# A change to a kernel

A Trainium2 kernel in raw Bass. Each change is traced through the code before it is run; then its result is given, and at the end why.

## The inputs

From the reference program:

~~~python
kernel_name = 'mk_recurrent_d1_jaxref_r8_bffde0'
_drawn_inputs = setup_inputs
def setup_inputs(seed: int=0):
    np.random.seed(seed)
    _w = jnp.asarray
    def _L0_attn_setup():
        import jax, jax.numpy as jnp
        import numpy as np
        from jax.scipy.special import logsumexp
        B, L, E = (2, 128, 128)
        H, D = (8, 64)
        N_ITERS = 20
        key = jax.random.key(seed)
        ks = jax.random.split(key, 5)
        s_in = 1.0 / np.sqrt(E)
        s_out = 1.0 / np.sqrt(H * D)
        return {'x': jax.random.normal(ks[0], (B, L, E), jnp.float32), 'Wq': jax.random.normal(ks[1], (E, H * D), jnp.float32) * s_in, 'bq': jnp.zeros((H * D,), jnp.float32), 'Wk': jax.random.normal(ks[2], (E, H * D), jnp.float32) * s_in, 'bk': jnp.zeros((H * D,), jnp.float32), 'Wv': jax.random.normal(ks[3], (E, H * D), jnp.float32) * s_in, 'bv': jnp.zeros((H * D,), jnp.float32), 'Wo': jax.random.normal(ks[4], (H * D, E), jnp.float32) * s_out, 'bo': jnp.zeros((E,), jnp.float32)}
    _L0_attn_in = _L0_attn_setup()
    def _L0_ffn_setup():
        import jax, jax.numpy as jnp
        import numpy as np
        B, N, D = (4, 256, 128)
        SPARSITY = 0.01
        key = jax.random.key(seed)
        k1, k2, k3 = jax.random.split(key, 3)
        x = jax.random.normal(k1, (B, N, D), dtype=jnp.float32)
        spatial = jax.random.normal(k2, (D, D), dtype=jnp.float32) * 0.02
        freq = jnp.fft.fft(spatial, axis=-1)
        k = int(D * SPARSITY)
        mag = jnp.abs(freq)
        kth = jax.lax.top_k(mag, k)[0][:, -1:]
        w_sparse = jnp.where(mag >= kth, freq, 0.0 + 0j)
        bias = jax.random.normal(k3, (D,), dtype=jnp.float32) * 0.01
        return {'x': x, 'w_freq_real': jnp.real(w_sparse).astype(jnp.float32), 'w_freq_imag': jnp.imag(w_sparse).astype(jnp.float32), 'bias': bias}
    _L0_ffn_in = _L0_ffn_setup()
    _d = {'L0_attn_x': _L0_attn_in['x'], 'L0_attn_Wq': _L0_attn_in['Wq'], 'L0_attn_bq': _L0_attn_in['bq'], 'L0_attn_Wk': _L0_attn_in['Wk'], 'L0_attn_bk': _L0_attn_in['bk'], 'L0_attn_Wv': _L0_attn_in['Wv'], 'L0_attn_bv': _L0_attn_in['bv'], 'L0_attn_Wo': _L0_attn_in['Wo'], 'L0_attn_bo': _L0_attn_in['bo'], 'L0_ffn_w_freq_real': _L0_ffn_in['w_freq_real'], 'L0_ffn_w_freq_imag': _L0_ffn_in['w_freq_imag'], 'L0_ffn_bias': _L0_ffn_in['bias']}
    _x0 = _d['L0_attn_x']
    _d['L0_attn_x'] = jax.random.normal(jax.random.fold_in(jax.random.key(seed), 1), (2, 1024, 128), dtype=_x0.dtype)
    del _x0
    return _d
def setup_inputs(seed=0):
    import zlib
    import numpy as np
    out = dict(_drawn_inputs(seed))
    spreads = {'L0_attn_bq': (0.0, 0.8),
     'L0_attn_bk': (0.0, 0.8),
     'L0_attn_bv': (0.0, 0.342),
     'L0_attn_bo': (0.0, 0.351)}
    factors = {'L0_ffn_bias': 8.0}
    for name, (base, spread) in spreads.items():
        noise = np.random.default_rng([zlib.crc32(name.encode()), seed]).standard_normal(out[name].shape)
        drawn = base * np.exp(spread * noise) if base else spread * noise
        out[name] = jnp.asarray(drawn.astype(out[name].dtype))
    for name, factor in factors.items():
        out[name] = (out[name] * factor).astype(out[name].dtype)
    return out
~~~

## The kernel

This version passes the check below. Parts that the changes do not touch are left out, as marked.

~~~python
from contextlib import ExitStack
import math
import concourse.bass as bass
from concourse import mybir
F32 = mybir.dt.float32
F16 = mybir.dt.float16
BF16 = mybir.dt.bfloat16
ACT = mybir.ActivationFunctionType
ALU = mybir.AluOpType
AX = mybir.AxisListType
P = 128
B, L, E = 2, 1024, 128
H, D = 8, 64
NT = L // P
NM = B * H
ITERS = 20
HALF = ITERS // 2
EPS = 1e-5
SCALE = 1.0 / math.sqrt(D)
SHIFT = 14 * math.log(2.0)
G = 4
GW = P // G
HALF_L = L // 2
A_ROW = D
def high_halves(ap):
    return ap.bitcast(BF16)[:, 1::2]
def gated_sinkhorn_attention(nc, a, q_hi, q_lo, k_hi, k_lo, v_dram, o_dram, g_dram, out):
    with ExitStack() as ctx:
        def sb(name, shape, dt=F32):
            return ctx.enter_context(nc.sbuf_tensor(name, shape, dt))
        def sem(name):
            return ctx.enter_context(nc.semaphore(name))
        k_jp = [sb(f"k_jp{s}", [P, NT, 2, L], F16) for s in range(3)]
        k_ip = [sb(f"k_ip{s}", [P, 2, NT, L], F16) for s in range(3)]
        q_main, q_ext = sb("q_main", [P, L], F16), sb("q_ext", [P, L], F16)
# ... lines 36 to 42 left out
        ps_mv = {r: ctx.enter_context(nc.psum_tensor(f"ps_{r}", [P, 512], F32)) for r in "XY"}
        ps_log = [ctx.enter_context(nc.psum_tensor(f"ps_log{i}", [P, 2, 512], F32)) for i in range(2)]
        ps_row = ctx.enter_context(nc.psum_tensor("ps_row", [P, 2, 512], F32))
# ... lines 46 to 52 left out
        row_ps, row_ready = sem("row_ps"), sem("row_ready")
# ... lines 54 to 59 left out
        x_in, c_in, w_in = [sem(f"x_in{b}") for b in range(B)], sem("c_in"), sem("w_in")
        const_ready, ln_step, var_ready, std_ready = sem("const_ready"), sem("ln_step"), sem("var_ready"), sem("std_ready")
        w_mm, w_hi, w_out = sem("w_mm"), sem("w_hi"), sem("w_out")
        stored_first, stored, stored_v = sem("stored_first"), sem("stored"), [sem(f"stored_v{b}") for b in range(B)]
        sig_done, g_done = sem("sig_done"), sem("g_done")
        e_in, e_ident = sem("e_in"), sem("e_ident")
        e_turned, e_copied = sem("e_turned"), sem("e_copied")
        e_mm, e_read = sem("e_mm"), sem("e_read")
        e_step, e_out, e_written = sem("e_step"), sem("e_out"), sem("e_written")
        block = ctx.enter_context(nc.Block())
        def o_stage(s):
            return k_ip[s][:, 0, 0, :].bitcast(F32)
        def k_stage(s, buf):
            width = P // 2
            at = (NT - 2 + buf) * width
            return k_ip[s][:, :, :, :].rearrange("p h t n -> p (h t) n").bitcast(F32)[:, :, at:at + width]
        def flat(k, dt=F32):
            names = "p t h n -> p (t h n)"
            return k[:, :, :, :].rearrange(names).bitcast(dt) if dt != F16 else k[:, :, :, :].rearrange(names)
        T = B * NT
        taken = [0]
        def piece(n):
            taken[0] += n
            return flat(k_ip[2])[:, taken[0] - n:taken[0]]
        i_x = flat(k_jp[0])[:, 0:T * E].rearrange("p (t e) -> p t e", e=E)
        i_sq = flat(k_jp[0])[:, T * E:2 * T * E].rearrange("p (t e) -> p t e", e=E)
        i_hl = {n: flat(k, F16).rearrange("p (h c t) -> p h c t", h=2, c=H // 2) for n, k in (("q", k_jp[1]), ("k", k_ip[1]))}
        i_v = flat(k_jp[2])[:, 0:NT * H * D].rearrange("p (t n) -> p t n", t=NT)
        i_y = flat(k_jp[2])[:, NT * H * D:NT * H * D + T * E].rearrange("p (t e) -> p t e", e=E)
        i_sig = flat(k_jp[2])[:, NT * H * D + T * E:NT * H * D + 2 * T * E].rearrange("p (t e) -> p t e", e=E)
        i_xT = piece(B * L)
        i_w = {n: piece(H * D) for n in "qkv"}
        i_b = {"q": piece(H // 2), "k": piece(H // 2), "v": piece(H * D), "gate": piece(E)}
        w_re, w_im, d_cos, d_sin, neg_sin, a_re, a_im, gate_map, i_id = (piece(P) for _ in range(9))
        mean, var, rstd = piece(T), piece(T), piece(T)
        eps = piece(1)
        def qk(pair, b):
            return [("qk", n, pair, 2 * b + c) for n in "qk" for c in range(2)]
        FIRST = [("turn", 0), ("turn", 1)] + qk(0, 0)
        LATER = [("turn", 2), ("turn", 3)] + [i for pair in range(1, H // 2) for i in qk(pair, 0)] + \
                [("fourier", 0), ("fourier", 1), ("fourier", 2)] + [("gate", c) for c in range(T // 4)] + \
                [i for pair in range(H // 2) for i in qk(pair, 1)] + [("v", t) for t in range(T)]
        ITEMS = FIRST + LATER
        GATE_DONE = ITEMS.index(("gate", T // 4 - 1))
        PER_SLOT = -(-len(LATER) // (2 * NT))
        def items_after(n):
            first = len(FIRST) + n * PER_SLOT
            return range(first, min(first + PER_SLOT, len(ITEMS)))
        def item_bank(i):
            return ps_mv["XY"[i % 2]]
        N_STORED = 16 * (2 * (B * H - 2) + 1)
# ... lines 111 to 117 left out
        UNITS = [[(t, c) for c in range(4)] for t in range(NT)] + [[(t, c) for c in range(3)] for t in range(NT, 2 * NT)] + \
                [[(t + i, 3) for i in range(4)] for t in (NT, NT + 4)]
        GROUP = [u // 4 for u in range(2 * NT)] + [4, 5]
        EARLY = 2 * NT
        def o_view(R):
            if isinstance(R, int) and R - 2 >= STORED:
                h = R - 2 - H
                return e_o[:, NT:2 * NT, h * D:(h + 1) * D]
            return None
        def vec3(s, side):
            return vec[s, side][:, :].rearrange("p (t c) -> p t c", c=3)
        def maxima(s, t):
            return vec3(slot(s + 1), "v")[:, t, 1]
        def vec_bf(s, side):
            return vec[s, side][:, :].bitcast(BF16).rearrange("p (t c two) -> p t c two", c=3, two=2)[:, :, :, 1]
        def slot(m_mod):
            return m_mod % 3
        def count(role, R, it, half):
            first = 2 * HALF * (R - 1) if role == "X" else 2 * HALF * R
            return first + 2 * it + half
        def role_slot(role, s):
            return slot(s + 2) if role == "X" else slot(s)
        def wait(eng, semaphore, value):
            if not isinstance(value, int) or value > 0:
                eng.wait_ge(semaphore, value)
        def rounds(eng, one_round):
            one_round(0, 0, False, True, True, False)
            one_round(1, 1, True, True, True, False)
            with eng.Fori(0, 4) as t:
                for c in range(3):
                    one_round(t * 3 + (2 + c), (2 + c) % 3, True, True, True, True)
            one_round(14, 14 % 3, True, True, True, True)
            one_round(15, 0, True, True, False, True)
            one_round(16, 1, True, False, False, True)
            one_round(17, 2, False, False, False, True)
        @block.tensor
        def _(pe):
# ... lines 155 to 180 left out
            def row_logits(m, t, buf):
                pe.wait_ge(qk_in, 96 * (m + 1))
                wait(pe, lo_done, NT * m)
                wait(pe, rows_done, NT * m + t - 1)
                for f in range(2):
                    last = nc.tensor.matmul(ps_log[buf][:, f, :], q_main[0:D, bass.ts(t, P)],
                                            k_main[0:D, f * HALF_L:(f + 1) * HALF_L], start=True, stop=True)
                last.then_inc(log_ready, 1)
            def column_logits(m, t, buf):
                pe.wait_ge(row_ready, m + 1)
                wait(pe, lo_done, NT * m + t - 1)
                for f in range(2):
                    cols = slice(f * HALF_L, (f + 1) * HALF_L)
                    nc.tensor.matmul(ps_log[buf][:, f, :], k_main[:, bass.ts(t, P)], q_main[:, cols], start=True, stop=False)
                    last = nc.tensor.matmul(ps_log[buf][:, f, :], k_ext[0:A_ROW + 1, bass.ts(t, P)], q_ext[0:A_ROW + 1, cols],
                                            start=False, stop=True)
                last.then_inc(log_ready, 1)
            def shifts_as_row(m):
                pe.wait_ge(neg_ready, (NT + 1) * m + 1)
                for t in range(NT):
                    last = nc.tensor.matmul(ps_row[A_ROW:A_ROW + 1, t // 4, (t % 4) * P:(t % 4 + 1) * P], neg_max[:, t:t + 1],
                                            ident[:, :], start=True, stop=True)
                last.then_inc(row_ps, 1)
# ... lines 204 to 228 left out
            def heads_times_wo(u):
                c_out = GROUP[u]
                pe.wait_ge(e_copied, u + 1)
                if c_out >= 2:
                    pe.wait_ge(e_read, c_out - 1)
                for i, (t, c) in enumerate(UNITS[u]):
                    alone = u >= EARLY
                    last = nc.tensor.matmul(ps_log[1][:, c_out % 2, (t % 4) * P:(t % 4 + 1) * P], e_oT[:, u % 2, i * P:(i + 1) * P],
                                            e_wo[:, c, :], start=(alone or i == 0), stop=(alone or i == len(UNITS[u]) - 1))
                last.then_inc(e_mm, 1)
            def input_item(i):
                bank, item = item_bank(i), ITEMS[i]
                if i >= 2:
                    pe.wait_ge(w_out, i - 1)
                if item[0] == "turn":
                    pe.wait_ge(ln_step, LN_STEPS[item[1] // 2])
                    for j in range(4):
                        last = nc.tensor.transpose(bank[:, j * P:(j + 1) * P], i_x[:, 4 * item[1] + j, :], i_id)
                elif item[0] == "qk":
                    _, n, pair, c = item
                    if i - 1 == ITEMS.index(("turn", c)) + 0 or i < len(FIRST):
                        pe.wait_ge(w_out, min(i, ITEMS.index(("turn", c)) + 1))
                    last = nc.tensor.matmul(bank[:, :], i_w[n][:, pair * P:(pair + 1) * P], i_xT[:, c * 512:(c + 1) * 512], start=True, stop=True)
                elif item[0] == "fourier":
                    if item[1] == 2:
                        pe.wait_ge(w_out, i)
                    first, second = ((w_re, d_cos), (w_im, d_sin)), ((w_im, d_cos), (w_re, neg_sin))
                    (l0, r0), (l1, r1) = (first, second, ((a_re, d_cos), (a_im, neg_sin)))[item[1]]
                    nc.tensor.matmul(bank[:, 0:P], l0, r0, start=True, stop=False)
                    last = nc.tensor.matmul(bank[:, 0:P], l1, r1, start=False, stop=True)
                elif item[0] == "gate":
                    if item[1] == 0:
                        pe.wait_ge(w_out, i)
                    for j in range(4):
                        t = 4 * item[1] + j
                        last = nc.tensor.matmul(bank[:, j * P:(j + 1) * P], i_xT[:, t * P:(t + 1) * P], gate_map, start=True, stop=True)
                else:
                    t = item[1]
                    last = nc.tensor.matmul(bank[:, :], i_xT[:, t * P:(t + 1) * P], i_w["v"], start=True, stop=True)
                last.then_inc(w_mm, 1)
            pe.wait_ge(const_ready, 4)
            for i in range(len(FIRST)):
                if i == 2:
                    pe.wait_ge(w_in, 16 * 7)
# ... lines 273 to 284 left out
            def one_round(R, s, has_x, has_y, builds, finishes):
                m = R + 1
                def step(it, after=lambda slot_no: None):
                    for half in range(2):
                        if has_x:
                            product("X", R, s, it, half)
                        after(2 * half)
                        if has_y:
                            product("Y", R, s, it, half)
                        after(2 * half + 1)
                def between(it, n):
                    at = 4 * it + n
                    if finishes and at in VALUES_AT:
                        values(R, s, VALUES_AT.index(at))
                    if builds and at in ROWS_AT:
                        for t in (0, 1):
                            row_logits(m, 2 * ROWS_AT.index(at) + t, t)
                    if builds and at == SHIFT_AT:
                        shifts_as_row(m)
                for it in range(BUILD_IT):
                    step(it, lambda n: between(it, n))
                if builds:
                    with pe.Fori(0, NT // 2) as i:
                        for j in range(2):
                            step(i * 2 + (BUILD_IT + j), lambda n: column_logits(m, i * 2 + j, j) if n == 0 else None)
                elif has_y:
                    with pe.Fori(BUILD_IT, HALF) as it:
                        step(it)
                elif has_x:
                    def output_unit(it, n):
                        if n % 2 == 0:
                            u = 2 * (it - BUILD_IT) + n // 2
                            turn_heads(u)
                            if u:
                                heads_times_wo(u - 1)
                    for it in range(BUILD_IT, HALF):
                        step(it, lambda n: output_unit(it, n))
                    heads_times_wo(EARLY - 1)
# ... lines 323 to 328 left out
        def _(dve):
            nc.vector.memset(k_ext[A_ROW:A_ROW + 1, :], 1.0).then_inc(init, 1)
            def split(s, side, semaphore, n):
                v, bf = vec3(s, side), vec_bf(s, side)
                nc.vector.tensor_tensor(v[:, :, 1], v[:, :, 0], bf[:, :, 0], ALU.subtract).then_inc(semaphore, 1)
                dve.wait_ge(semaphore, n + 1)
                return nc.vector.tensor_tensor(v[:, :, 2], v[:, :, 1], bf[:, :, 1], ALU.subtract)
# ... lines 336 to 355 left out
            def row_max(m, s, t, buf):
                dve.wait_ge(log_ready, 2 * NT * m + t + 1)
                nc.vector.reduce_max(maxima(s, bass.ds(t, 1)), ps_log[buf][:, :, :], axis=AX.XY).then_inc(rows_done, 1)
            def negate_rows(m, s):
                dve.wait_ge(rows_done, NT * m + NT)
                nc.vector.tensor_scalar(neg_max[:, :], maxima(s, slice(None)), -1.0, None, ALU.mult).then_inc(neg_ready, 1)
            def column_max(m, s, t, buf):
                col = bass.ts(t, 1)
                dve.wait_ge(log_ready, 2 * NT * m + NT + t + 1)
                nc.vector.reduce_max(maxima(s, col), ps_log[buf][:, :, :], axis=AX.XY).then_inc(max_step, 1)
                dve.wait_ge(max_step, NT * m + t + 1)
                nc.vector.tensor_scalar(neg_max[:, col], maxima(s, col), -1.0, None, ALU.mult).then_inc(neg_ready, 1)
                dve.wait_ge(neg_ready, (NT + 1) * m + t + 2)
                nc.vector.tensor_scalar(maxima(s, col), neg_max[:, col], SCALE, SHIFT, ALU.mult, ALU.add).then_inc(bias_ready, 1)
            def sum_values(R, s, c):
                o = o_stage(slot(s + 1)).rearrange("p (t d) -> p t d", d=D)
                dve.wait_ge(av_mm, 4 * (R - 2) + c + 1)
                nc.vector.reduce_sum(o[:, 2 * c:2 * c + 2, :],
                                     ps_row[:, c % 2, 0:6 * D].rearrange("p (i c d) -> p i d c", i=2, c=3),
                                     axis=AX.X).then_inc(av_sum, 1)
            e_steps = [0]
            def output_group(c):
                tiles = slice(4 * (c if c < 4 else c - 2), 4 * (c if c < 4 else c - 2) + 4)
                y = e_y[:, tiles, :]
                dve.wait_ge(e_mm, 4 * (c + 1) if c < 4 else EARLY + c - 3)
                more = e_bo.unsqueeze(1).broadcast_to([P, 4, E]) if c < 4 else y
                nc.vector.tensor_tensor(y, ps_log[1][:, c % 2, :].rearrange("p (t e) -> p t e", t=4), more, ALU.add).then_inc(e_read, 1)
                if c in (2, 3):
                    return
                dve.wait_ge(e_read, c + 1)
                e_steps[0] += 1
                nc.vector.tensor_tensor(y, y, e_g[:, tiles, :], ALU.mult).then_inc(e_step, 1)
                dve.wait_ge(e_step, e_steps[0])
                nc.vector.tensor_tensor(y, y, e_x[:, tiles, :], ALU.add).then_inc(e_out, 1)
            def one_round(R, s, has_x, has_y, builds, finishes):
                m = R + 1
                def step(it, after=lambda slot_no: None):
                    for half in range(2):
                        if has_x:
                            factor("X", R, s, it, half)
                        after(2 * half)
                        if has_y:
                            factor("Y", R, s, it, half)
                        after(2 * half + 1)
                def between(it, n):
                    at = 4 * it + n
                    if finishes and at in VALUES_AT:
                        sum_values(R, s, VALUES_AT.index(at))
                    if builds and at in ROWS_AT:
                        for t in (0, 1):
                            row_max(m, s, 2 * ROWS_AT.index(at) + t, t)
                        if at == ROWS_AT[-1]:
                            negate_rows(m, s)
                    if finishes and at == SHIFT_AT:
                        dve.wait_ge(o_ready, R - 1)
                for it in range(BUILD_IT):
                    step(it, lambda n: between(it, n))
                if builds:
                    with dve.Fori(0, NT // 2) as i:
                        for j in range(2):
                            step(i * 2 + (BUILD_IT + j), lambda n: column_max(m, s, i * 2 + j, j) if n == 0 else None)
                    dve.wait_ge(v0_exp, m + 1)
                    split(slot(s + 1), "v", v0_step, m).then_inc(v0_ready, 1)
                elif has_y:
                    with dve.Fori(BUILD_IT, HALF) as it:
                        step(it)
                elif has_x:
                    for it in range(BUILD_IT, HALF):
                        step(it, lambda n: output_group((it - BUILD_IT) // 2 - 1) if n == 0 and it > BUILD_IT and it % 2 == 0 else None)
                    output_group(3)
            steps = [0]
            def then(ins):
                steps[0] += 1
                ins.then_inc(ln_step, 1)
                dve.wait_ge(ln_step, steps[0])
            def over_tokens(ap, b):
                return ap[:, b * NT:(b + 1) * NT].unsqueeze(2).broadcast_to([P, NT, E])
            def variances(b):
                part = slice(b * NT, (b + 1) * NT)
                then(nc.vector.reduce_sum(mean[:, part], i_x[:, part, :], axis=AX.X))
                then(nc.vector.tensor_scalar(mean[:, part], mean[:, part], 1.0 / E, None, ALU.mult))
                then(nc.vector.tensor_tensor(i_x[:, part, :], i_x[:, part, :], over_tokens(mean, b), ALU.subtract))
                then(nc.vector.tensor_tensor(i_sq[:, part, :], i_x[:, part, :], i_x[:, part, :], ALU.mult))
                nc.vector.reduce_sum(var[:, part], i_sq[:, part, :], axis=AX.X).then_inc(var_ready, 1)
            def normalise(b):
                part = slice(b * NT, (b + 1) * NT)
                dve.wait_ge(std_ready, b + 1)
                then(nc.vector.reciprocal(rstd[:, part], var[:, part]))
                then(nc.vector.tensor_tensor(i_x[:, part, :], i_x[:, part, :], over_tokens(rstd, b), ALU.mult))
            def input_item(i):
                bank, item = item_bank(i), ITEMS[i]
                dve.wait_ge(w_mm, i + 1)
                if item[0] == "turn":
                    ins = nc.vector.tensor_copy(i_xT[:, item[1] * 512:(item[1] + 1) * 512], bank[:, :])
                elif item[0] == "qk":
                    _, n, pair, c = item
                    part = i_hl[n][:, :, pair, c * 512:(c + 1) * 512]
                    dve.wait_ge(w_hi, sum(it[0] == "qk" for it in ITEMS[:i + 1]))
                    ins = nc.vector.scalar_tensor_tensor(part[:, 1], bank[:, :], i_b[n][:, pair:pair + 1], part[:, 0], ALU.add, ALU.subtract)
                elif item[0] == "fourier":
                    ins = nc.vector.tensor_scalar((a_re, a_im, gate_map)[item[1]], bank[:, 0:P], (1.0, 1.0, 1.0 / E)[item[1]], None, ALU.mult)
                elif item[0] == "gate":
                    ins = nc.vector.tensor_tensor(i_y[:, 4 * item[1]:4 * item[1] + 4, :], bank[:, :].rearrange("p (t e) -> p t e", t=4),
                                                  i_b["gate"].unsqueeze(1).broadcast_to([P, 4, E]), ALU.add)
                else:
                    t = item[1]
                    if t == NT:
                        dve.wait_ge(stored_v[0], 16 * NT)
                    ins = nc.vector.tensor_tensor(i_v[:, t % NT, :], bank[:, :], i_b["v"], ALU.add)
                ins.then_inc(w_out, 1)
            dve.wait_ge(x_in[0], 16)
            variances(0)
            normalise(0)
            dve.wait_ge(x_in[1], 16)
            variances(1)
            dve.wait_ge(w_in, 16 * 7)
            for i in range(len(FIRST)):
                input_item(i)
            normalise(1)
            assert steps[0] == LN_STEPS[1]
            for t in range(NT):
                row_max(0, 2, t, t % 2)
                for i in items_after(t):
                    input_item(i)
            negate_rows(0, 2)
            for t in range(NT):
# ... lines 482 to 486 left out
            dve.wait_ge(sig_done, 1)
            nc.vector.tensor_tensor(i_y, i_y, i_sig, ALU.mult).then_inc(g_done, 1)
            rounds(dve, one_round)
            output_group(4)
            output_group(5)
        @block.scalar
        def _(act):
            def exponentials(m, s, t, buf):
                k = k_jp[slot(s + 1)]
                logits = ps_log[buf][:, :, :].rearrange("p f n -> p (f n)")
                bias = maxima(s, bass.ds(t, 1))
                wait(act, lo_done, NT * m + t - 1)
                act.wait_ge(bias_ready, NT * m + t + 1)
                nc.scalar.activation(k[:, bass.ds(t, 1), 0, :], logits.unsqueeze(1), ACT.Exp, bias=bias, scale=SCALE).then_inc(exp_done, 1)
                nc.scalar.activation(k_stage(slot(s + 1), buf), logits.rearrange("p (b n) -> p b n", b=2 * NT), ACT.Exp, bias=bias,
                                     scale=SCALE).then_inc(exp_done, 1)
            def row_to_operand(m):
                act.wait_ge(row_ps, m + 1)
                nc.scalar.activation(q_ext[A_ROW:A_ROW + 1, :], ps_row[A_ROW:A_ROW + 1, :, :].rearrange("p f n -> p (f n)"), ACT.Copy)\
                    .then_inc(row_ready, 1)
            def starting_v(m, s):
                nc.scalar.activation(vec3(slot(s + 1), "v")[:, :, 0], neg_max[:, :], ACT.Exp, scale=-SCALE).then_inc(v0_exp, 1)
            def copy_unit(u):
                act.wait_ge(e_turned, u + 1)
                if u >= 2:
                    act.wait_ge(e_mm, u - 1)
                width = len(UNITS[u]) * P
                nc.scalar.activation(e_oT[:, u % 2, 0:width], ps_log[0][:, u % 2, 0:width], ACT.Copy).then_inc(e_copied, 1)
            def input_item(i):
                if ITEMS[i][0] == "qk":
                    _, n, pair, c = ITEMS[i]
                    act.wait_ge(w_mm, i + 1)
                    nc.scalar.activation(i_hl[n][:, 0, pair, c * 512:(c + 1) * 512], item_bank(i)[:, :], ACT.Identity,
                                         bias=i_b[n][:, pair:pair + 1]).then_inc(w_hi, 1)
            act.wait_ge(const_ready, 1)
            for b in range(B):
                part = slice(b * NT, (b + 1) * NT)
                act.wait_ge(var_ready, b + 1)
                nc.scalar.activation(var[:, part], var[:, part], ACT.Sqrt, bias=eps, scale=1.0 / E).then_inc(std_ready, 1)
            act.wait_ge(w_in, 16 * 7)
            for i in range(len(FIRST)):
                input_item(i)
            for t in range(NT):
                for i in items_after(t):
                    input_item(i)
            row_to_operand(0)
            for t in range(NT):
                exponentials(0, 2, t, t % 2)
                for i in items_after(NT + t):
                    input_item(i)
            starting_v(0, 2)
            act.wait_ge(w_out, GATE_DONE + 1)
            nc.scalar.activation(i_sig, i_y, ACT.Sigmoid).then_inc(sig_done, 1)
            def one_round(R, s, has_x, has_y, builds, finishes):
                m = R + 1
                if finishes:
                    for c in range(2):
                        act.wait_ge(w_step, 2 * (R - 2) + c + 1)
                        nc.scalar.activation(vals_bf[:, c, :], vals[:, :], ACT.Copy).then_inc(w_copied, 1)
                if not builds:
                    if has_x and not has_y:
                        for u in range(EARLY):
                            copy_unit(u)
                    return
                row_to_operand(m)
                if isinstance(R, int) and R == 0:
                    act.wait_ge(stored, N_STORED)
                wait(act, av_mm, 4 * (m - 2) if not isinstance(m, int) or m >= 3 else 0)
                wait(act, o_out, 16 * (m - 2) if not isinstance(m, int) or m >= 3 else 0)
                with act.Fori(0, NT // 2) as i:
                    for j in range(2):
                        exponentials(m, s, i * 2 + j, j)
                starting_v(m, s)
            rounds(act, one_round)
            copy_unit(EARLY)
            copy_unit(EARLY + 1)
        @block.gpsimd
        def _(pool):
            nc.gpsimd.memset(eps, EPS).then_inc(const_ready, 1)
            nc.gpsimd.memset(i_id, 0.0).then_inc(const_ready, 1)
            pool.wait_ge(const_ready, 2)
            nc.gpsimd.affine_select(out=i_id, in_=i_id, compare_op=ALU.not_equal, fill=1.0,
                                    base=0, pattern=[[-1, P]], channel_multiplier=1).then_inc(const_ready, 1)
# ... lines 570 to 590 left out
            def one_round(R, s, has_x, has_y, builds, finishes):
                if isinstance(R, int) and R == NM:
                    pool.wait_ge(av_mm, 4 * STORED)
                    pool.wait_ge(o_out, 16 * STORED)
                    nc.gpsimd.memset(e_id, 0.0).then_inc(e_ident, 1)
                    pool.wait_ge(e_ident, 1)
                    nc.gpsimd.affine_select(out=e_id, in_=e_id, compare_op=ALU.not_equal, fill=1.0,
                                            base=0, pattern=[[-1, P]], channel_multiplier=1).then_inc(e_ident, 1)
                if finishes:
                    values_and_output(R, slot(s + 1))
                if builds:
                    k = k_jp[slot(s + 1)]
                    with pool.Fori(0, NT // 2) as i:
                        for j in range(2):
                            t = i * 2 + j
                            pool.wait_ge(exp_done, 2 * NT * (R + 1) + 2 * t + 2)
                            pieces = "p o (b n) -> p (o b) n"
                            nc.gpsimd.tensor_tensor(k[:, bass.ds(t, 1), 1, :].rearrange(pieces, b=2 * NT), k_stage(slot(s + 1), j),
                                                    k[:, bass.ds(t, 1), 0, :].rearrange(pieces, b=2 * NT), ALU.subtract).then_inc(lo_done, 1)
            one_round(-1, 2, False, False, True, False)
            rounds(pool, one_round)
        @block.sync
        def _(sp):
            def load_qk(m):
                if m == 0:
                    sp.wait_ge(stored_first, 16 * 4)
                for dst, src in ((q_main[0:D, :], q_hi), (q_main[D:P, :], q_lo), (q_ext[0:D, :], q_hi),
                                 (k_main[0:D, :], k_hi), (k_main[D:P, :], k_hi), (k_ext[0:D, :], k_lo)):
                    sp.dma_start(dst, src[m]).then_inc(qk_in, 16)
            def turn_tile(m, ms, t):
                sp.wait_ge(lo_done, NT * m + t + 1)
                sp.dma_start_transpose(k_ip[ms][:, :, :, t * P:(t + 1) * P].rearrange("p h t n -> p (h t) n"),
                                       k_jp[ms][:, t, :, :].rearrange("p h n -> p (h n)")).then_inc(turned, 16)
# ... lines 624 to 635 left out
            def store_item(i):
                item = ITEMS[i]
                if item[0] == "qk" and item[3] % 2:
                    _, n, pair, c = item
                    b = c // 2
                    m = b * H + 2 * pair
                    sp.wait_ge(w_out, i + 1)
                    for h, dst in enumerate({"q": (q_hi, q_lo), "k": (k_hi, k_lo)}[n]):
                        sp.dma_start(dst[m:m + 2].rearrange("m d t -> (m d) t"), i_hl[n][:, h, pair, b * L:(b + 1) * L])\
                            .then_inc(stored_first if m == 0 else stored, 16)
                        n_stored[0] += m > 0
                if item[0] == "v":
                    b, t = item[1] // NT, item[1] % NT
                    sp.wait_ge(w_out, i + 1)
                    sp.dma_start(v_dram[b * H:(b + 1) * H, :, t, :].rearrange("h p d -> p h d"),
                                 i_v[:, t, :].rearrange("p (h d) -> p h d", h=H)).then_inc(stored_v[b], 16)
            for i in range(len(FIRST)):
                store_item(i)
            load_qk(0)
# ... lines 655 to 664 left out
            def one_round(R, s, has_x, has_y, builds, finishes):
                m = R + 1
                if builds:
                    sp.wait_ge(log_ready, 2 * NT * m)
                    if R == 1:
                        sp.wait_ge(stored, N_STORED)
                        for b in range(B):
                            sp.wait_ge(stored_v[b], 16 * NT)
                    load_qk(m)
                if finishes:
                    sp.wait_ge(av_mm, 4 * (R - 1))
                if has_x:
                    sp.dma_start(vals[:, :].unsqueeze(1),
                                 v_dram[bass.ds(R - 1, 1)].rearrange("m p t d -> p m (t d)")).then_inc(v_in, 16)
                if finishes and R - 2 < STORED:
                    sp.wait_ge(o_ready, R - 1)
                    o = o_stage(slot(s + 1))
                    sp.dma_start(o_dram[bass.ds(R - 2, 1)].rearrange("m p t d -> p m (t d)"), o.unsqueeze(1)).then_inc(o_out, 16)
                if R == NM - 1:
                    sp.wait_ge(o_out, 16 * STORED)
                    for i in range(STORED):
                        b, h = i // H, i % H
                        sp.dma_start(e_o[:, b * NT:(b + 1) * NT, h * D:(h + 1) * D], o_dram[i]).then_inc(e_in, 16)
                    sp.dma_start(e_wo, a["L0_attn_Wo"].rearrange("(c p) e -> p c e", p=P)).then_inc(e_in, 16)
                    sp.dma_start(e_bo, a["L0_attn_bo"].rearrange("(a n) -> a n", a=1).partition_broadcast(P)).then_inc(e_in, 16)
                    sp.dma_start(e_x, a["L0_attn_x"].rearrange("b (t p) e -> p (b t) e", p=P)).then_inc(e_in, 16)
                    sp.dma_start(e_g, g_dram).then_inc(e_in, 16)
                if builds:
                    if finishes:
                        sp.wait_ge(o_out, 16 * (R - 1))
                    for t in range(NT):
                        turn_tile(m, slot(s + 1), t)
            for R in range(0, NM + 2):
                one_round(R, R % 3, 1 <= R <= NM, 0 <= R < NM, R + 1 < NM, R >= 2)
            out_tiles = out.rearrange("b (t p) e -> p (b t) e", p=P)
            for c in range(4):
                sp.wait_ge(e_out, c + 1)
                sp.dma_start(out_tiles[:, 4 * c:4 * c + 4, :], e_y[:, 4 * c:4 * c + 4, :]).then_inc(e_written, 16)
            sp.wait_ge(e_written, 16 * 4)
CHAIN = 6
LN_STEPS = (6, 12)
VALUES_AT = (1, 2, 3, 4)
ROWS_AT = (2, 3, 4, 5)
SHIFT_AT = 6
BUILD_IT = HALF - NT
STORED = NM - 2
INIT = 2
def build(nc, a, out):
    def scratch(name, shape, dt):
        return nc.dram_tensor(name, shape, dt, kind="Internal").ap()
    q_hi, q_lo, k_hi, k_lo = (scratch(n, [NM, D, L], F16) for n in ("q_hi", "q_lo", "k_hi", "k_lo"))
    v_dram = scratch("v_scratch", [NM, P, NT, D], F32)
    o_dram = scratch("o_scratch", [STORED, P, NT, D], F32)
    g_dram = scratch("g_scratch", [P, B * NT, E], F32)
    gated_sinkhorn_attention(nc, a, q_hi, q_lo, k_hi, k_lo, v_dram, o_dram, g_dram, out)
_INS = ["L0_attn_x", "L0_attn_Wq", "L0_attn_bq", "L0_attn_Wk", "L0_attn_bk", "L0_attn_Wv", "L0_attn_bv", "L0_attn_Wo", "L0_attn_bo",
        "L0_ffn_w_freq_real", "L0_ffn_w_freq_imag", "L0_ffn_bias"]
def kernel(**inputs):
# ... lines 723 to 728 left out
    turn = 2.0 * _np.pi * (_np.outer(_np.arange(E), _np.arange(E)) % E) / E
    arrays["dft_cos"] = _np.cos(turn).astype(_np.float32)
    arrays["dft_sin"] = _np.sin(turn).astype(_np.float32)
    aps = {name: nc.dram_tensor(f"in_{name}", a.shape, _mybir.dt.from_np(a.dtype), kind="ExternalInput").ap() for name, a in arrays.items()}
    out = nc.dram_tensor("out_0", (B, L, E), _mybir.dt.float32, kind="ExternalOutput").ap()
# ... lines 734 to 737 left out
~~~

## The check

Each version is built for the chip and then run in the instruction-level simulator with its race detector on. The run must end, and the outputs must be finite and agree with the reference within bounds. A version can fail by a data race, a semaphore race, a deadlock, NaN or inf, wrong values, a read of memory that it has not written, or a refusal by the build. The simulator fills memory that was never written with NaN and refuses most reads of bytes that still belong to an earlier tile. The race detector takes semaphore waits and drains, with what follows from them, as order. Queue order serves between TensorE's matmuls and transposes, except in the row-tile case below; on another engine it does not order a compute instruction's write after an earlier compute instruction's read, whatever the distance. It also counts as data races, when nothing orders them, two engines on one PSUM bank and 32-partition quadrant, reads included; two matmuls from different row tiles of one tiling mode into one bank and quadrant; and two Pool instructions in which different Q7 cores both read or both write the same 16 partitions, the cores being counted from each operand's start partition. A wait on an engine's compute instruction covers its earlier compute instructions. Most reads of SBUF or PSUM bytes last written under another tensor's name are refused, padding included.

## Change 1, to the kernel above

~~~diff
--- before.py
+++ after.py
@@ -61,6 +61,7 @@
         const_ready, ln_step, var_ready, std_ready = sem("const_ready"), sem("ln_step"), sem("var_ready"), sem("std_ready")
         w_mm, w_hi, w_out = sem("w_mm"), sem("w_hi"), sem("w_out")
         stored_first, stored, stored_v = sem("stored_first"), sem("stored"), [sem(f"stored_v{b}") for b in range(B)]
+        v_mm, v_out, v_sum = sem("v_mm"), sem("v_out"), sem("v_sum")
         sig_done, g_done = sem("sig_done"), sem("g_done")
         e_in, e_ident = sem("e_in"), sem("e_ident")
         e_turned, e_copied = sem("e_turned"), sem("e_copied")
@@ -84,23 +85,23 @@
         i_x = flat(k_jp[0])[:, 0:T * E].rearrange("p (t e) -> p t e", e=E)
         i_sq = flat(k_jp[0])[:, T * E:2 * T * E].rearrange("p (t e) -> p t e", e=E)
         i_hl = {n: flat(k, F16).rearrange("p (h c t) -> p h c t", h=2, c=H // 2) for n, k in (("q", k_jp[1]), ("k", k_ip[1]))}
-        i_v = flat(k_jp[2])[:, 0:NT * H * D].rearrange("p (t n) -> p t n", t=NT)
-        i_y = flat(k_jp[2])[:, NT * H * D:NT * H * D + T * E].rearrange("p (t e) -> p t e", e=E)
-        i_sig = flat(k_jp[2])[:, NT * H * D + T * E:NT * H * D + 2 * T * E].rearrange("p (t e) -> p t e", e=E)
+        i_v = flat(k_jp[2]).rearrange("p (t n) -> p t n", t=T)
         i_xT = piece(B * L)
-        i_w = {n: piece(H * D) for n in "qkv"}
+        i_w = {"v": piece(H * D)}
         i_b = {"q": piece(H // 2), "k": piece(H // 2), "v": piece(H * D), "gate": piece(E)}
-        w_re, w_im, d_cos, d_sin, neg_sin, a_re, a_im, gate_map, i_id = (piece(P) for _ in range(9))
+        i_y = piece(T * E).rearrange("p (t e) -> p t e", e=E)
         mean, var, rstd = piece(T), piece(T), piece(T)
         eps = piece(1)
+        i_sig = flat(k_ip[2])[:, taken[0]:taken[0] + T * E].rearrange("p (t e) -> p t e", e=E)
+        i_w["q"], i_w["k"] = piece(H * D), piece(H * D)
+        w_re, w_im, d_cos, d_sin, neg_sin, a_re, a_im, gate_map, i_id = (piece(P) for _ in range(9))
         def qk(pair, b):
             return [("qk", n, pair, 2 * b + c) for n in "qk" for c in range(2)]
         FIRST = [("turn", 0), ("turn", 1)] + qk(0, 0)
-        LATER = [("turn", 2), ("turn", 3)] + [i for pair in range(1, H // 2) for i in qk(pair, 0)] + \
-                [("fourier", 0), ("fourier", 1), ("fourier", 2)] + [("gate", c) for c in range(T // 4)] + \
-                [i for pair in range(H // 2) for i in qk(pair, 1)] + [("v", t) for t in range(T)]
+        LATER = [i for pair in range(1, H // 2) for i in qk(pair, 0)] + [("turn", 2), ("turn", 3)] + \
+                [("fourier", 0), ("fourier", 1), ("fourier", 2)] + [i for pair in range(H // 2) for i in qk(pair, 1)] + \
+                [("gate", c) for c in range(T // 4)]
         ITEMS = FIRST + LATER
-        GATE_DONE = ITEMS.index(("gate", T // 4 - 1))
         PER_SLOT = -(-len(LATER) // (2 * NT))
         def items_after(n):
             first = len(FIRST) + n * PER_SLOT
@@ -188,6 +189,8 @@
                 last.then_inc(log_ready, 1)
             def column_logits(m, t, buf):
                 pe.wait_ge(row_ready, m + 1)
+                if isinstance(m, int) and m == 1:
+                    pe.wait_ge(v_out, 2)
                 wait(pe, lo_done, NT * m + t - 1)
                 for f in range(2):
                     cols = slice(f * HALF_L, (f + 1) * HALF_L)
@@ -241,13 +244,13 @@
                 if i >= 2:
                     pe.wait_ge(w_out, i - 1)
                 if item[0] == "turn":
-                    pe.wait_ge(ln_step, LN_STEPS[item[1] // 2])
+                    pe.wait_ge(ln_step, LN_STEPS * (item[1] // 2 + 1))
                     for j in range(4):
                         last = nc.tensor.transpose(bank[:, j * P:(j + 1) * P], i_x[:, 4 * item[1] + j, :], i_id)
                 elif item[0] == "qk":
                     _, n, pair, c = item
-                    if i - 1 == ITEMS.index(("turn", c)) + 0 or i < len(FIRST):
-                        pe.wait_ge(w_out, min(i, ITEMS.index(("turn", c)) + 1))
+                    if i - 2 < ITEMS.index(("turn", c)):
+                        pe.wait_ge(w_out, ITEMS.index(("turn", c)) + 1)
                     last = nc.tensor.matmul(bank[:, :], i_w[n][:, pair * P:(pair + 1) * P], i_xT[:, c * 512:(c + 1) * 512], start=True, stop=True)
                 elif item[0] == "fourier":
                     if item[1] == 2:
@@ -257,15 +260,13 @@
                     nc.tensor.matmul(bank[:, 0:P], l0, r0, start=True, stop=False)
                     last = nc.tensor.matmul(bank[:, 0:P], l1, r1, start=False, stop=True)
                 elif item[0] == "gate":
-                    if item[1] == 0:
-                        pe.wait_ge(w_out, i)
                     for j in range(4):
                         t = 4 * item[1] + j
                         last = nc.tensor.matmul(bank[:, j * P:(j + 1) * P], i_xT[:, t * P:(t + 1) * P], gate_map, start=True, stop=True)
-                else:
-                    t = item[1]
-                    last = nc.tensor.matmul(bank[:, :], i_xT[:, t * P:(t + 1) * P], i_w["v"], start=True, stop=True)
                 last.then_inc(w_mm, 1)
+            def project_values(t, bank):
+                pe.wait_ge(v_out, t + 1)
+                nc.tensor.matmul(ps_row[:, bank, :], i_xT[:, bass.ts(t, P)], i_w["v"], start=True, stop=True).then_inc(v_mm, 1)
             pe.wait_ge(const_ready, 4)
             for i in range(len(FIRST)):
                 if i == 2:
@@ -304,6 +305,11 @@
                 for it in range(BUILD_IT):
                     step(it, lambda n: between(it, n))
                 if builds:
+                    if isinstance(R, int) and R == 0:
+                        for t in range(NT):
+                            step(BUILD_IT + t, lambda n: project_values(2 * t + n // 2, n // 2) if n % 2 else
+                                 column_logits(m, t, t % 2) if n == 0 else None)
+                        return
                     with pe.Fori(0, NT // 2) as i:
                         for j in range(2):
                             step(i * 2 + (BUILD_IT + j), lambda n: column_logits(m, i * 2 + j, j) if n == 0 else None)
@@ -423,25 +429,31 @@
                     for it in range(BUILD_IT, HALF):
                         step(it, lambda n: output_group((it - BUILD_IT) // 2 - 1) if n == 0 and it > BUILD_IT and it % 2 == 0 else None)
                     output_group(3)
-            steps = [0]
-            def then(ins):
-                steps[0] += 1
-                ins.then_inc(ln_step, 1)
-                dve.wait_ge(ln_step, steps[0])
             def over_tokens(ap, b):
                 return ap[:, b * NT:(b + 1) * NT].unsqueeze(2).broadcast_to([P, NT, E])
-            def variances(b):
-                part = slice(b * NT, (b + 1) * NT)
-                then(nc.vector.reduce_sum(mean[:, part], i_x[:, part, :], axis=AX.X))
-                then(nc.vector.tensor_scalar(mean[:, part], mean[:, part], 1.0 / E, None, ALU.mult))
-                then(nc.vector.tensor_tensor(i_x[:, part, :], i_x[:, part, :], over_tokens(mean, b), ALU.subtract))
-                then(nc.vector.tensor_tensor(i_sq[:, part, :], i_x[:, part, :], i_x[:, part, :], ALU.mult))
-                nc.vector.reduce_sum(var[:, part], i_sq[:, part, :], axis=AX.X).then_inc(var_ready, 1)
             def normalise(b):
                 part = slice(b * NT, (b + 1) * NT)
+                x = i_x[:, part, :]
+                first = LN_STEPS * b
+                dve.wait_ge(x_in[b], 16)
+                nc.vector.reduce_sum(mean[:, part], x, axis=AX.X).then_inc(ln_step, 1)
+                yield
+                dve.wait_ge(ln_step, first + 1)
+                nc.vector.tensor_scalar(mean[:, part], mean[:, part], 1.0 / E, None, ALU.mult).then_inc(ln_step, 1)
+                dve.wait_ge(ln_step, first + 2)
+                nc.vector.tensor_tensor(x, x, over_tokens(mean, b), ALU.subtract).then_inc(ln_step, 1)
+                yield
+                dve.wait_ge(ln_step, first + 3)
+                nc.vector.tensor_tensor(i_sq[:, part, :], x, x, ALU.mult).then_inc(ln_step, 1)
+                yield
+                dve.wait_ge(ln_step, first + 4)
+                nc.vector.reduce_sum(var[:, part], i_sq[:, part, :], axis=AX.X).then_inc(var_ready, 1)
+                yield
                 dve.wait_ge(std_ready, b + 1)
-                then(nc.vector.reciprocal(rstd[:, part], var[:, part]))
-                then(nc.vector.tensor_tensor(i_x[:, part, :], i_x[:, part, :], over_tokens(rstd, b), ALU.mult))
+                nc.vector.reciprocal(rstd[:, part], var[:, part]).then_inc(ln_step, 1)
+                dve.wait_ge(ln_step, first + 5)
+                nc.vector.tensor_tensor(x, x, over_tokens(rstd, b), ALU.mult).then_inc(ln_step, 1)
+                yield
             def input_item(i):
                 bank, item = item_bank(i), ITEMS[i]
                 dve.wait_ge(w_mm, i + 1)
@@ -454,27 +466,20 @@
                     ins = nc.vector.scalar_tensor_tensor(part[:, 1], bank[:, :], i_b[n][:, pair:pair + 1], part[:, 0], ALU.add, ALU.subtract)
                 elif item[0] == "fourier":
                     ins = nc.vector.tensor_scalar((a_re, a_im, gate_map)[item[1]], bank[:, 0:P], (1.0, 1.0, 1.0 / E)[item[1]], None, ALU.mult)
-                elif item[0] == "gate":
+                else:
                     ins = nc.vector.tensor_tensor(i_y[:, 4 * item[1]:4 * item[1] + 4, :], bank[:, :].rearrange("p (t e) -> p t e", t=4),
                                                   i_b["gate"].unsqueeze(1).broadcast_to([P, 4, E]), ALU.add)
-                else:
-                    t = item[1]
-                    if t == NT:
-                        dve.wait_ge(stored_v[0], 16 * NT)
-                    ins = nc.vector.tensor_tensor(i_v[:, t % NT, :], bank[:, :], i_b["v"], ALU.add)
                 ins.then_inc(w_out, 1)
-            dve.wait_ge(x_in[0], 16)
-            variances(0)
-            normalise(0)
-            dve.wait_ge(x_in[1], 16)
-            variances(1)
+            for _ in normalise(0):
+                pass
             dve.wait_ge(w_in, 16 * 7)
             for i in range(len(FIRST)):
                 input_item(i)
-            normalise(1)
-            assert steps[0] == LN_STEPS[1]
+            second = normalise(1)
             for t in range(NT):
                 row_max(0, 2, t, t % 2)
+                for _ in range(2):
+                    next(second, None)
                 for i in items_after(t):
                     input_item(i)
             negate_rows(0, 2)
@@ -502,6 +507,10 @@
                                      scale=SCALE).then_inc(exp_done, 1)
             def row_to_operand(m):
                 act.wait_ge(row_ps, m + 1)
+                if isinstance(m, int) and m == 1:
+                    nc.scalar.activation(q_ext[A_ROW:A_ROW + 1, 0:HALF_L], ps_row[A_ROW:A_ROW + 1, 0, :], ACT.Copy).then_inc(row_ready, 1)
+                    nc.scalar.activation(q_ext[A_ROW:A_ROW + 1, HALF_L:L], ps_row[A_ROW:A_ROW + 1, 1, :], ACT.Copy).then_inc(v_out, 2)
+                    return
                 nc.scalar.activation(q_ext[A_ROW:A_ROW + 1, :], ps_row[A_ROW:A_ROW + 1, :, :].rearrange("p f n -> p (f n)"), ACT.Copy)\
                     .then_inc(row_ready, 1)
             def starting_v(m, s):
@@ -519,23 +528,26 @@
                     nc.scalar.activation(i_hl[n][:, 0, pair, c * 512:(c + 1) * 512], item_bank(i)[:, :], ACT.Identity,
                                          bias=i_b[n][:, pair:pair + 1]).then_inc(w_hi, 1)
             act.wait_ge(const_ready, 1)
-            for b in range(B):
+            def deviation(b):
                 part = slice(b * NT, (b + 1) * NT)
                 act.wait_ge(var_ready, b + 1)
                 nc.scalar.activation(var[:, part], var[:, part], ACT.Sqrt, bias=eps, scale=1.0 / E).then_inc(std_ready, 1)
+            deviation(0)
             act.wait_ge(w_in, 16 * 7)
             for i in range(len(FIRST)):
                 input_item(i)
             for t in range(NT):
                 for i in items_after(t):
                     input_item(i)
+                if t == 1:
+                    deviation(1)
             row_to_operand(0)
             for t in range(NT):
                 exponentials(0, 2, t, t % 2)
                 for i in items_after(NT + t):
                     input_item(i)
             starting_v(0, 2)
-            act.wait_ge(w_out, GATE_DONE + 1)
+            act.wait_ge(w_out, len(ITEMS))
             nc.scalar.activation(i_sig, i_y, ACT.Sigmoid).then_inc(sig_done, 1)
             def one_round(R, s, has_x, has_y, builds, finishes):
                 m = R + 1
@@ -553,9 +565,17 @@
                     act.wait_ge(stored, N_STORED)
                 wait(act, av_mm, 4 * (m - 2) if not isinstance(m, int) or m >= 3 else 0)
                 wait(act, o_out, 16 * (m - 2) if not isinstance(m, int) or m >= 3 else 0)
+                if isinstance(R, int) and R == 1:
+                    for b in range(B):
+                        act.wait_ge(stored_v[b], 16 * NT)
                 with act.Fori(0, NT // 2) as i:
                     for j in range(2):
                         exponentials(m, s, i * 2 + j, j)
+                        if isinstance(R, int) and R == 0:
+                            for bank in range(2):
+                                t = i * 4 + (2 * j + bank)
+                                act.wait_ge(v_mm, t + 1)
+                                nc.scalar.activation(i_v[:, bass.ds(t, 1), :], ps_row[:, bank, :].unsqueeze(1), ACT.Copy).then_inc(v_out, 1)
                 starting_v(m, s)
             rounds(act, one_round)
             copy_unit(EARLY)
@@ -607,6 +627,11 @@
                             pieces = "p o (b n) -> p (o b) n"
                             nc.gpsimd.tensor_tensor(k[:, bass.ds(t, 1), 1, :].rearrange(pieces, b=2 * NT), k_stage(slot(s + 1), j),
                                                     k[:, bass.ds(t, 1), 0, :].rearrange(pieces, b=2 * NT), ALU.subtract).then_inc(lo_done, 1)
+                            if isinstance(R, int) and R == 0:
+                                for bank in range(2):
+                                    v = i_v[:, bass.ds(i * 4 + (2 * j + bank), 1), :]
+                                    pool.wait_ge(v_out, i * 4 + (2 * j + bank + 3))
+                                    nc.gpsimd.tensor_tensor(v, v, i_b["v"].unsqueeze(1), ALU.add).then_inc(v_sum, 1)
             one_round(-1, 2, False, False, True, False)
             rounds(pool, one_round)
         @block.sync
@@ -644,11 +669,6 @@
                         sp.dma_start(dst[m:m + 2].rearrange("m d t -> (m d) t"), i_hl[n][:, h, pair, b * L:(b + 1) * L])\
                             .then_inc(stored_first if m == 0 else stored, 16)
                         n_stored[0] += m > 0
-                if item[0] == "v":
-                    b, t = item[1] // NT, item[1] % NT
-                    sp.wait_ge(w_out, i + 1)
-                    sp.dma_start(v_dram[b * H:(b + 1) * H, :, t, :].rearrange("h p d -> p h d"),
-                                 i_v[:, t, :].rearrange("p (h d) -> p h d", h=H)).then_inc(stored_v[b], 16)
             for i in range(len(FIRST)):
                 store_item(i)
             load_qk(0)
@@ -694,6 +714,12 @@
                         sp.wait_ge(o_out, 16 * (R - 1))
                     for t in range(NT):
                         turn_tile(m, slot(s + 1), t)
+                        if R == 0:
+                            for t_v in (2 * t, 2 * t + 1):
+                                b = t_v // NT
+                                sp.wait_ge(v_sum, t_v + 1)
+                                sp.dma_start(v_dram[b * H:(b + 1) * H, :, t_v % NT, :].rearrange("h p d -> p h d"),
+                                             i_v[:, t_v, :].rearrange("p (h d) -> p h d", h=H)).then_inc(stored_v[b], 16)
             for R in range(0, NM + 2):
                 one_round(R, R % 3, 1 <= R <= NM, 0 <= R < NM, R + 1 < NM, R >= 2)
             out_tiles = out.rearrange("b (t p) e -> p (b t) e", p=P)
@@ -702,7 +728,7 @@
                 sp.dma_start(out_tiles[:, 4 * c:4 * c + 4, :], e_y[:, 4 * c:4 * c + 4, :]).then_inc(e_written, 16)
             sp.wait_ge(e_written, 16 * 4)
 CHAIN = 6
-LN_STEPS = (6, 12)
+LN_STEPS = 6
 VALUES_AT = (1, 2, 3, 4)
 ROWS_AT = (2, 3, 4, 5)
 SHIFT_AT = 6
~~~

### Trace

1. Hunks in order.
- New semaphores `v_mm`, `v_out`, `v_sum`.
- `i_v` becomes all of `flat(k_jp[2])`, 16 tiles of 512. `i_y` moves into `k_ip[2]` pieces. `i_sig` is a view at `taken[0]` that does not advance `taken`; `i_w["q"]`, `i_w["k"]` and the nine P-wide pieces follow. `LATER` is reordered, "v" items and `GATE_DONE` go.
- `column_logits`: wait `v_out >= 2` for m == 1.
- PE `input_item`: `ln_step` and `w_out` waits rewritten; the gate wait `w_out >= i` removed; `project_values` writes `ps_row[:, bank, :]`.
- PE round 0 unrolled, with `project_values`.
- DVE `normalise` becomes a generator; batch 1 interleaved with `row_max`.
- ACT: split `row_to_operand(1)`, `deviation(1)` after slot 1, sigmoid waits `w_out >= len(ITEMS)`, `stored_v` waits at R == 1, copies `ps_row` to `i_v` at R == 0.
- Pool adds `i_b["v"]` to `i_v`, increments `v_sum`.
- SP stores of V move into round 0.
- `LN_STEPS = 6`.

2. Layout of `flat(k_ip[2])`, 8192 fp32 per partition. `i_xT` 0–2047, `i_w["v"]` 2048–2559, `i_b` 2560–3207 (v at 2568–3079), `i_y` 3208–5255, mean/var/rstd to 5303, `eps` 5304. `i_sig` 5305–7352. `i_w["q"]` 5305–5816, `i_w["k"]` 5817–6328, P-pieces 6329–7480: `gate_map` 7225–7352, `i_id` 7353–7480. Everything is in bounds. `i_sig` overlays the q/k weights and all Fourier pieces, under the same tensor name.

3. Is that overlay ordered? `ITEMS` has 6 + 37 = 43 entries: qk batch 0 at 6–17, turns 18–19, fourier 20–22, qk batch 1 23–38, gate 39–42. The sigmoid waits `w_out >= 43`; each DVE item waited `w_mm >= i + 1`, so every PE read is complete. DVE's writes of `a_re`, `a_im`, `gate_map` are under the same count. The Pool write of `neg_sin` lies in left-out lines, but PE read it before item 21 finished. The overlay is safe.

4. The removed gate wait. Gate 0 is item 39 and waits `w_out >= 38`; `gate_map` is written by item 22 (count 23), `i_xT` turns by items 18–19. Covered. The qk condition: item 2 (c = 0) has 0 < 0 false, but `w_out >= 1` covers turn 0. Item 3 (c = 1): 1 < 1 false, `w_out >= 2` covers turn 1. Item 23 waits 22, past turn 3 at count 20.

5. `normalise(1)` interleave. `PER_SLOT` = ceil(37/16) = 3. Slot 0 runs segments 1–2, slot 1 segments 3–4 (`var_ready` = 2), slot 2 segment 5, which waits `std_ready >= 2`. ACT runs `deviation(1)` after its slot 1 items 9–11; these need `w_mm` 12, thus PE item 11, thus `w_out >= 10`, DVE item 9, which DVE issues in slot 1 after segment 4. No cycle. `ln_step` counts: batch 0 ends at 6, batch 1 waits 7, 8, 9, 10, 11 and ends at 12; PE turn 2 at item 18 waits 12. `reciprocal` reads `var` after `std_ready`; the reduce into `var` precedes ACT through `var_ready`. The counts agree.

6. `v_out` counting. `row_to_operand(1)` increments `row_ready` on the bank 0 copy and `v_out` by 2 on the bank 1 copy. `column_logits(1, ...)` gets an int m in the unrolled loop and waits `v_out >= 2`, so both halves of `q_ext` are in. Loop t: n = 0 column logits, n = 1 `project_values(2t, 0)`, n = 3 `project_values(2t + 1, 1)`. Project k waits `v_out >= k + 1`. Copy k takes `v_out` to k + 3, so project 2 (bank 0) waits copy 0, project 15 (bank 1) waits 16, copy 13. Projects 0 and 1 wait for values 1 and 2, after ACT read both banks. Is `v_out >= 1` ambiguous when the count jumps from 0 to 2? One instruction of one engine meets it, and PE had already waited for 2. Not a semaphore race.

7. Progress in round 0. ACT does `exponentials(t)`, then copies 2t, 2t+1 after `v_mm`. PE project 2t needs copy 2t−2, which follows exponentials t−1, which needs column logits t−1, already issued. Column logits t waits `lo_done >= 8 + t − 1`, Pool tile t−2; Pool's V adds of tile t−3 wait for copies up to 2t−5. Pool waits `v_out >= 4i + 2j + bank + 3`, exactly copy k done. Last trip: 18, reached. SP waits `v_sum` to 16. No deadlock in the printed lines; `product` and `factor` are left out.

8. Who else touches `k_jp[2]` before the copies into `i_v`? It holds only `i_hl`-free data now: `i_y` and `i_sig` moved out. Matrix 0 lives in slot 0, matrix 1 in slot 1 (s = 0). Round 1 builds matrix 2 into `k_jp[2]`; ACT waits `stored_v[b] >= 128` first, and Pool's low halves follow `exp_done`. `stored_v[b]` gets 8 × 16, waited only at the full 128. Closed.

9. Later writes to `k_ip[2]` in round 1: `k_stage(2, buf)` and `turn_tile(2, 2, t)`. Readers in round 0: PE reads `i_xT`, `i_w["v"]` (ACT waited `v_mm` 16); Pool reads `i_b["v"]` (stores wait `v_sum`, ACT and SP wait `stored_v`). DVE's gate product on `i_y` and the `g_dram` store: the store is left out, but `N_STORED` = 16 × (28 + 1) counts one DMA beyond the 28 qk stores, and ACT waits it at R == 0, SP at R == 1. Round 0's `k_stage(1)` overlays `i_hl["k"]`, behind the same wait.

10. `ps_row` after round 0. `shifts_as_row(2)` in round 1 writes partition 64 of both banks; is it ordered after ACT copies 14 and 15? It waits `neg_ready >= 19`, DVE `negate_rows(2)`. In round 0 DVE waited `v0_exp >= 2`, from `starting_v(1)`, which ACT issues after the copies; that wait covers them. Closed. `values` starts at R = 2. `shifts_as_row(1)` against project 0: both on PE, with `v_out` between them. Bank conflicts: while ACT's copies read one `ps_row` bank, PE's projects write the other only.

11. Pool neighbours. The lo subtract, then adds on different `i_v` tiles, all from partition 0 over 128 partitions, so each core keeps its 16 partitions; the shared read of `i_b["v"]` is by the same cores. The adds' operands are all SBUF fp32. `i_b["v"]` arrived under `w_in`, which ACT waited before `v_out`. The Trainium skill page "PSUM — Partial Sum Buffer" limits a matmul output to one bank; `ps_row[:, bank, :]` is 512 fp32. The ACT copy output is a dynamic slice of a bitcast view with an expression index, the same index form as in `k[:, bass.ds(t, 1), 0, :]`; start stays 4-byte aligned since tiles step 2048 bytes.

12. `v_dram` is read from R = 1 after SP's `stored_v` waits. The unrolled step passes int `it`, which the first two iterations already give `product`. The early `return` skips only branches not taken with `builds`.

13. Weighing. No printed access was left unordered. The riskiest are PE's rewrite of `ps_row` banks, closed by `pe.wait_ge(v_out, t + 1)`, and round 1's overwrite of `i_v`, closed by `act.wait_ge(stored_v[b], 16 * NT)`. The forecast is a pass, with residual risk in the left-out prologue ordering.

Verdict before the run: it passes the check (chance of passing: 66 in 100).

### Result

The version passed the check.

## Why change 1 passed

A near version deadlocked:

~~~text
DeadlockException: Deadlock detected!
simulate(): machine quiescent with 15 timeline(s) still parked — deadlock:
  Core 0: DVE waits for ACT, ACT waits for DVE.
  The program has branches, so an instruction said to be still to come may never run.
  Core 0: DVE is stuck at I-6640 (TensorScalarPtr, kernel.py:466): w_hi (Sem139) is 0 and must be >= 1. ACT I-10144 (Activation, kernel.py:528) would add 1, but comes 2 instructions after I-10141, where ACT is stuck; 31 more instructions would add to it.
[cut]
~~~

From that version to this one:

~~~diff
--- before.py
+++ after.py
@@ -529,8 +529,9 @@
                                          bias=i_b[n][:, pair:pair + 1]).then_inc(w_hi, 1)
             act.wait_ge(const_ready, 1)
-            for b in range(B):
+            def deviation(b):
                 part = slice(b * NT, (b + 1) * NT)
                 act.wait_ge(var_ready, b + 1)
                 nc.scalar.activation(var[:, part], var[:, part], ACT.Sqrt, bias=eps, scale=1.0 / E).then_inc(std_ready, 1)
+            deviation(0)
             act.wait_ge(w_in, 16 * 7)
             for i in range(len(FIRST)):
@@ -539,4 +540,6 @@
                 for i in items_after(t):
                     input_item(i)
+                if t == 1:
+                    deviation(1)
             row_to_operand(0)
             for t in range(NT):
~~~

The weak point is the order of ScalarE and VectorE around the second layer norm. The change moves batch 1's variance into DVE's slots: `next(second, None)` runs twice per slot, so `var_ready` reaches 2 only in slot 1, after all `FIRST` items. DVE's qk items wait on `w_hi`, which only ACT's `input_item` raises.

The near version kept `for b in range(B)` ahead of those items. ACT, stuck at I-10141 on `var_ready >= 2` (the message has it waiting for DVE, `var_ready` is the only DVE count it waits for before that point, and DVE had already passed `std_ready >= 1`), never reached I-10144, the first of 32 `w_hi` increments, while DVE stood at I-6640 needing `w_hi >= 1`. The original kernel had the same loop, protected by `variances(1)` running before the `FIRST` items.

This version calls `deviation(0)` early and `deviation(1)` under `if t == 1`. ACT's items 9–11 need `w_out >= 10`, DVE item 9, issued after the variance, so `var_ready` is 2 by then. DVE's slot 2 then finds `std_ready >= 2`. One slot later would cycle (not run): ACT item 14 needs `w_out >= 13`, DVE item 12, behind that wait.

The rule comes from the code and the message: an engine must not wait for a count whose producer first waits for an instruction later in the waiting engine's own stream. The chip was not run.

The trace in hindsight. One clause is false as written: step 12 says the early `return` skips only branches not taken with `builds`, but what it skips is the `pe.Fori(0, NT // 2)` loop of the `builds` branch, which the unrolled loop replaces; this does no harm. Step 5 decided it: it placed `var_ready` = 2 in slot 1 and `deviation(1)` after items 9–11, the order that avoids the cycle the near version fell into, although step 13 ranked other accesses as riskier. Steps resting on left-out lines or a guess: 3 (Pool as writer of `neg_sin`), 5 (PE's prologue order), 7 (`product`, `factor`), 9 (the 29th `stored` DMA taken as the `g_dram` store), 11 (`i_b["v"]` loaded under `w_in`). The pass settles, for the simulator, step 13's doubt about the prologue ordering and step 6's question on `v_out` jumping from 0 to 2.

To carry over. When a change delays a producer step on one engine into an interleaved loop, find the other engine's wait for that count and check that nothing queued behind the wait is needed before the producer's new position.
